# A change to a kernel

A Trainium2 kernel in raw Bass. Each change is traced through the code before it is run; then its result is given, and at the end why.

## The inputs

From the reference program:

~~~python
kernel_name = 'mk_recurrent_d1_jaxref_r4_19575c'
_drawn_inputs = setup_inputs
def setup_inputs(seed: int=0):
    np.random.seed(seed)
    _w = jnp.asarray
    def _L0_attn_setup():
        import jax, jax.numpy as jnp
        import numpy as np
        def soft_clamp(x, lo, hi, sharpness):
            c = (hi + lo) / 2.0
            r = (hi - lo) / 2.0
            xn = (x - c) / (r + 1e-08)
            return jnp.tanh(xn * sharpness) / sharpness * r + c
        key = jax.random.key(seed)
        ks = jax.random.split(key, 7)
        B, L, D, N = (2, 512, 256, 16)
        x = jax.random.normal(ks[0], (B, L, D), dtype=jnp.float32)
        Wdt = jax.random.normal(ks[1], (D, D), dtype=jnp.float32) * 0.02
        bdt = jnp.full((D,), -2.0, dtype=jnp.float32)
        WB = jax.random.normal(ks[2], (N, D), dtype=jnp.float32) * (1.0 / np.sqrt(D))
        WC = jax.random.normal(ks[3], (N, D), dtype=jnp.float32) * (1.0 / np.sqrt(D))
        A_log = jax.random.normal(ks[4], (D, N), dtype=jnp.float32) * 0.1
        Dp = jnp.full((D,), 0.1, dtype=jnp.float32)
        return {'x': x, 'Wdt': Wdt, 'bdt': bdt, 'WB': WB, 'WC': WC, 'A_log': A_log, 'Dp': Dp}
    _L0_attn_in = _L0_attn_setup()
    def _L0_ffn_setup():
        import jax, jax.numpy as jnp
        import numpy as np
        import math
        N_EXP = 8
        TOP_K = 2
        CAPACITY_FACTOR = 1.25
        def _capacity(num_tokens):
            cap = math.floor(TOP_K * CAPACITY_FACTOR * num_tokens / N_EXP)
            cap += cap % 2
            return int(cap)
        key = jax.random.key(seed)
        k1, k2, k3, k4 = jax.random.split(key, 4)
        B, C, d = (4, 256, 256)
        x = jax.random.normal(k1, (B, C, d), dtype=jnp.float32)
        w_g = jax.random.normal(k2, (d, N_EXP), dtype=jnp.float32) * 0.02
        c_fc = jax.random.normal(k3, (N_EXP, d, 4 * d), dtype=jnp.float32) * 0.02
        c_proj = jax.random.normal(k4, (N_EXP, 4 * d, d), dtype=jnp.float32) * 0.02
        return {'x': x, 'w_g': w_g, 'c_fc': c_fc, 'c_proj': c_proj}
    _L0_ffn_in = _L0_ffn_setup()
    _d = {'L0_attn_x': _L0_attn_in['x'], 'L0_attn_Wdt': _L0_attn_in['Wdt'], 'L0_attn_bdt': _L0_attn_in['bdt'], 'L0_attn_WB': _L0_attn_in['WB'], 'L0_attn_WC': _L0_attn_in['WC'], 'L0_attn_A_log': _L0_attn_in['A_log'], 'L0_attn_Dp': _L0_attn_in['Dp'], 'L0_ffn_w_g': _L0_ffn_in['w_g'], 'L0_ffn_c_fc': _L0_ffn_in['c_fc'], 'L0_ffn_c_proj': _L0_ffn_in['c_proj']}
    _x0 = _d['L0_attn_x']
    _d['L0_attn_x'] = jax.random.normal(jax.random.fold_in(jax.random.key(seed), 1), (4, 1024, 256), dtype=_x0.dtype)
    del _x0
    return _d
def setup_inputs(seed=0):
    import zlib
    import numpy as np
    out = dict(_drawn_inputs(seed))
    spreads = {'L0_attn_bdt': (-2.0, 0.6), 'L0_attn_Dp': (0.10000000149011612, 0.6)}
    factors = {'L0_attn_Wdt': 8.0, 'L0_attn_A_log': 8.0}
    for name, (base, spread) in spreads.items():
        noise = np.random.default_rng([zlib.crc32(name.encode()), seed]).standard_normal(out[name].shape)
        drawn = base * np.exp(spread * noise) if base else spread * noise
        out[name] = jnp.asarray(drawn.astype(out[name].dtype))
    for name, factor in factors.items():
        out[name] = (out[name] * factor).astype(out[name].dtype)
    return out
~~~

## The kernel

This version passes the check below. Parts that the changes do not touch are left out, as marked.

~~~python
from contextlib import ExitStack
import concourse.bass as bass
from concourse import mybir
NB, NT, D, NS = 4, 1024, 256, 16
NE, CAP, FF = 8, 1280, 1024
P = 128
DH = D // P
TOK = NB * NT
TILES = TOK // P
CH = NT // P
HALF = 64
NHALF = NT // HALF
BLK = 16
NBLK = NT // BLK
BPB = P // BLK
QUAD = 4
QPB = BLK // QUAD
RING = 2 * BLK
SLOTS = NE * CAP
TS = 256
TPE = CAP // TS
SC = SLOTS // P
EC = CAP // P
YPAD = 2 * BLK
FC = FF // P
CLAMP = 20.0
DT_LO, DT_HI, SHARP = 0.001, 0.1, 0.5
DT_C, DT_R = (DT_HI + DT_LO) / 2, (DT_HI - DT_LO) / 2
WIN = 2 * QUAD - 1
NG = NB * DH
BC_BANKS = (4, 0)
Z_BANKS = ((2, 3), (5, 7))
CONSTS = 22
def build(nc, x, wdtT, bdt, wb, wc, a_log, dpar, w_g, c_fc, c_proj, out):
    f32, bf16, i32 = mybir.dt.float32, mybir.dt.bfloat16, mybir.dt.int32
    ALU, ACT, AX = mybir.AluOpType, mybir.ActivationFunctionType, mybir.AxisListType
    ctx = ExitStack()
    span = lambda first, count: slice(first, first + count)
    with ctx:
        def sb(name, shape, dt=f32):
            return ctx.enter_context(nc.sbuf_tensor(name, shape, dt))
        def sem(name):
            return ctx.enter_context(nc.semaphore(name))
        xnd = nc.dram_tensor("xnd", (TOK + P, D), f32, kind="Internal").ap()
        moe = nc.dram_tensor("moe", (2 * TOK + P, D), f32, kind="Internal").ap()
        feed = nc.dram_tensor("feed", (CH, P, 2, NB * DH * P), f32, kind="Internal").ap()
        dx = nc.dram_tensor("dx", (NT + YPAD, NB, D), f32, kind="Internal").ap()
        ys = nc.dram_tensor("ys", (NT + YPAD, NB, D), f32, kind="Internal").ap()
# ... lines 49 to 56 left out
        dtbias = sb("dtbias", [P, 1])
        a16 = sb("a16", [P, DH * NS])
        be = sb("be", [P, NT, 2])
        ccol = sb("ccol", [P, BLK + NT])
        mv = sb("mv", [P, TILES, 2])
        rstd = sb("rstd", [P, TILES])
        wsel = sb("wsel", [P, 2, TILES])
        slot_src = sb("slot_src", [P, SC + EC], i32)
        slot_dst = sb("slot_dst", [P, SC], i32)
        ARENA = 40704
        arena = sb("arena", [P, ARENA])
        at = [0]
        def take(n):
            at[0] += n
            assert at[0] <= ARENA, at[0]
            return arena[:, at[0] - n:at[0]]
        SD = NB * DH * HALF
        tanhb = take(2 * P * HALF).rearrange("p (f s t) -> p f s t", f=2, t=HALF)
        stage = take(2 * 2 * SD).rearrange("p (f w s) -> p f w s", f=2, w=2)
        da = take(RING * P).rearrange("p (t d) -> p t d", d=P)
        ur = take(RING * P).rearrange("p (t d) -> p t d", d=P)
        hr_at = at[0]
        hr = take(RING * P).rearrange("p (t d) -> p t d", d=P)
        win = take(BLK * NG * WIN).rearrange("p (t c g) -> p t c g", g=NG, c=WIN)
        xt = take(DH * TS).rearrange("p (k s) -> p k s", k=DH)
        hid = take(FC * TS).rearrange("p (k s) -> p k s", k=FC)
        yrow = take(2 * D).rearrange("p (c d) -> p c d", c=2)
        wf = sb("wf", [P, DH, FF])[:, :, :]
        wp = sb("wp", [P, FC, D])[:, :, :]
        ysb = take(P)
        xin = take(P)
        dxt = take(P)
        vv = take(P)
        junk = take(2 * P).rearrange("p (f d) -> p f d", f=2)
        junkq = take(2)
        ac = take(2)
        sums = take(2)
        qv = take(1)
        mx = take(1)
        sv = take(RING * 2).rearrange("p (t w) -> p t w", w=2)
        cs = take(2 * BLK).rearrange("p (f t) -> p f t", f=2)
        ring_be = take(RING * 2).rearrange("p (t w) -> p t w", w=2)
        gtail = take(4 * NB * D).rearrange("p (s b d) -> p s b d", s=4, b=NB)
        at2 = [0]
        def lay(n):
            at2[0] += n
            assert at2[0] <= ARENA, at2[0]
            return arena[:, at2[0] - n:at2[0]]
        xnat = lay(TILES * D).rearrange("p (b i d) -> p b i d", b=NB, i=CH)
        xnT = lay(CH * DH * NB * P).rearrange("p (i k b t) -> p i k b t", i=CH, k=DH, b=NB)
        spl = lay(CH * DH * NB * P).rearrange("p (i k m) -> p i k m", i=CH, k=DH)
        rel = lay(2 * DH * NB * P).rearrange("p (f k m) -> p f k m", f=2, k=DH)
        fst = lay(2 * 2 * 2 * SD).rearrange("p (f w s) -> p f w s", f=2, w=2)
        dtc = fst[:, :, 0, :]
        dxc = fst[:, :, 1, :]
        sq = rel[:, 0]
        sqb = lay(P)
        dsb = lay(P)
        dxn = lay(2 * NB * D).rearrange("p (f b d) -> p f b d", f=2, b=NB)
        wdt_sb = lay(DH * D).rearrange("p (k m) -> p k m", k=DH)
        wb_sb = lay(DH * 32).rearrange("p (k m) -> p k m", k=DH)
        wc_sb = lay(DH * 32).rearrange("p (k m) -> p k m", k=DH)
        wg_sb = lay(DH * NE).rearrange("p (k m) -> p k m", k=DH)
        dpb = lay(D)
        bdt_sb = lay(DH)
        stats = lay(2 * NB * 6).rearrange("p (f b s) -> p f b s", f=2, b=NB)
        vare = lay(CH * NB).rearrange("p (i b) -> p i b", i=CH)
        JT = TILES
        lg = lay(NE * JT).rearrange("p (e j) -> p e j", e=NE)
        lgw = lay(NE * JT).rearrange("p (e j) -> p e j", e=NE)
        iom = lay(NE * JT).rearrange("p (e j) -> p e j", e=NE)
        iom_i = lay(NE * JT).bitcast(i32).rearrange("p (e j) -> p e j", e=NE)
        tmp = lay(NE * JT).rearrange("p (e j) -> p e j", e=NE)
        ohb = lay(NE * 2 * JT).rearrange("p (e k j) -> p e k j", e=NE, k=2)
        ohf = lay(NE * 2 * JT).rearrange("p (e k j) -> p e k j", e=NE, k=2)
        rkt = lay(NE * 2 * JT).rearrange("p (e k j) -> p e k j", e=NE, k=2)
# ... lines 133 to 147 left out
        cols_i = lay(P).bitcast(i32)
        cols = lay(P)
        pcol = lay(1)
        acc = lay(SC)
# ... lines 152 to 169 left out
        ps = [ctx.enter_context(nc.psum_tensor(f"ps{i}", [P, 512], f32)) for i in range(8)]
# ... lines 171 to 192 left out
        sq_ready = sem("sq_ready")
        sqb_ready = sem("sqb_ready")
        e_ps = sem("e_ps")
        e_chain = sem("e_chain")
        e_used = sem("e_used")
        dt_ready = sem("dt_ready")
        fst_ready = sem("fst_ready")
# ... lines 200 to 222 left out
        h_ready = sem("h_ready")
        q_ready = sem("q_ready")
        v_ready = sem("v_ready")
        m_ready = sem("m_ready")
        s_ready = sem("s_ready")
        ac_ready = sem("ac_ready")
# ... lines 229 to 275 left out
        QUADS, MOE_QUADS, COMBINE_AT = NT // QUAD, 232, 240
# ... lines 277 to 299 left out
        def _(sp):
# ... lines 301 to 308 left out
            for i in range(CH):
# ... lines 310 to 313 left out
                sp.dma_start(moe[i * NT:(i + 1) * NT, :].rearrange("(r p) d -> p r d", p=P),
                             zeros[:, 0:D].unsqueeze(1).broadcast_to([P, CH, D])).then_inc(moe_zero, 16)
            for i in range(CH):
                sp.wait_ge(fst_ready, i + 1)
# ... lines 318 to 326 left out
            def load_feed(f, chunk):
                sp.dma_start(stage[:, f, 0, :].rearrange("p (g t) -> p g t", t=HALF),
                             feed[chunk, :, 0, :].rearrange("c p (g h t) -> (c p) h g t", h=2, t=HALF)[:, f]).then_inc(stage_in, 16)
                sp.dma_start(stage[:, f, 1, :],
                             feed[chunk, :, 1, :].rearrange("c p (h s) -> (c p) h s", h=2)[:, f]).then_inc(stage_in, 16)
# ... lines 332 to 334 left out
            def load_dx(n, at):
                sp.wait_ge(y_done, n + 1)
                sp.dma_start(dxt, dx[at, :, :].rearrange("t b (k d) -> (t b k) d", k=DH)).then_inc(dx_in, 16)
            def store_y(n, at):
                sp.wait_ge(y_sb, n + 1)
                sp.dma_start(ys[at, :, :].rearrange("t b (k d) -> (t b k) d", k=DH), ysb).then_inc(y_out, 16)
            def load_pair(i):
                for k in range(2):
                    sp.dma_start(pair_in[i % 3][:, k], moe[k * TOK:(k + 1) * TOK, :].rearrange("(b i p) d -> p b i d", p=P, i=CH)[:, :, i, :])\
                        .then_inc(g_in[i % 3], 16)
            for blk in range(NBLK):
                load_dx(blk, span(blk * BLK, BLK))
                if blk in first_up:
                    m = first_up[blk]
# ... lines 349 to 352 left out
                if blk % 4 == 0 and blk + 4 < NBLK:
                    half = blk // 4
                    sp.wait_ge(tanh_done, half + 1)
                    load_feed(1 - half % 2, span((half + 1) // 2, 1))
                store_y(blk, span(blk * BLK, BLK))
                if blk == COMBINE_AT // QPB - 1:
                    sp.wait_ge(ye_out, 32 * NE * TPE)
# ... lines 360 to 384 left out
        def _(pool):
            g = nc.gpsimd
            n = [0]
            def made(ins):
                n[0] += 1
                ins.then_inc(consts, 1)
# ... lines 391 to 426 left out
            for i in range(CH + 3):
# ... lines 428 to 430 left out
                if i >= 3:
                    c = i - 3
                    pool.wait_ge(sp_half, c + 1)
                    g.tensor_tensor(spl[:, c], spl[:, c], rel[:, c % 2], ALU.add).then_inc(sp_ready, 1)
            def time_steps(i):
                pool.wait_ge(th_ready, i + 1)
                if i >= 2:
                    pool.wait_ge(fst_done[i % 2], 16 * (i // 2))
                    pool.wait_ge(fst_ready, i - 1)
                g.tensor_scalar(dtc[:, i % 2], spl[:, i].rearrange("p k m -> p (k m)"), DT_R / SHARP, DT_C, ALU.mult, ALU.add)\
                    .then_inc(dt_ready, 1)
            def moe_rows(n):
                pool.wait_ge(hi_half, n + 1)
                if n >= 2:
                    pool.wait_ge(hot_used, n - 1)
                g.tensor_tensor(hirow[:, n % 2], hihot,
                                rowid.rearrange("p k j -> p (k j)")[:, 8 * n:8 * (n + 1)].unsqueeze(2).broadcast_to([P, 8, SC]),
                                ALU.mult).then_inc(hi_ready, 1)
            time_steps(0)
            g.tensor_scalar(dt0.rearrange("p (g t) -> p g t", t=HALF),
                            spl[:, 0].rearrange("p k (b h t) -> p h (k b) t", b=NB, h=2)[:, 0],
                            DT_R / SHARP, DT_C, ALU.mult, ALU.add).then_inc(dt0_ready, 1)
            for i in range(CH):
                if i + 1 < CH:
                    time_steps(i + 1)
                moe_rows(i)
            def gather(c, rows):
                g.indirect_dma_start(out=xrow[:, c, :], out_offset=None, in_=xnd,
                                     in_offset=bass.IndirectOffsetOnAxis(ap=rows, axis=0)).then_inc(xrow_in, 16)
            def scatter(c, rows):
                g.indirect_dma_start(out=moe, out_offset=bass.IndirectOffsetOnAxis(ap=rows, axis=0),
                                     in_=yrow[:, c, :], in_offset=None).then_inc(ye_out, 16)
            pool.sem_inc(loop_go, 1)
            pool.wait_ge(loop_go, 5)
            g.memset(win, 0.0).then_inc(init_win, 1)
            g.memset(sv, 1.0).then_inc(init_win, 1)
            pool.wait_ge(init_win, 2)
            pool.wait_ge(moe_zero, 16 * CH)
# ... lines 469 to 474 left out
            gather(1, slot_src[:, 1:2])
            def scale_of(slot, count):
                pool.wait_ge(m_ready, count)
                g.tensor_tensor(sv[:, slot, 1:2], mx, neghalf[:, 0:1], ALU.pow).then_inc(s_ready, 1)
            def scaled_c(half, ccols, count, blk):
                pool.wait_ge(s_ready, count)
                pool.wait_ge(win_ready, max(1, blk - 1))
                g.tensor_tensor(cs[:, blk % 2], ccols, sv[:, half * BLK:(half + 1) * BLK, 1], ALU.mult).then_inc(cs_ready, 1)
            for step in range(NT):
                if step in at_step:
# ... lines 485 to 491 left out
                if step in freed_at:
                    pool.wait_ge(ye_out, 32 * (freed_at[step] + 1))
                scale_of((step - 1) % RING, step + 1 + BLK)
                if step % BLK == 0:
                    scaled_c(1 - step // BLK % 2, ccol[:, span(step, BLK)], step + 1 + BLK, step // BLK + 1)
                if step in freed_at:
                    pool.sem_inc(yrow_free, 1)
                if step in at_step:
# ... lines 500 to 502 left out
                    else:
                        scatter(c, slot_dst[:, 2 * i + c:2 * i + c + 1])
            scale_of(RING - 1, NT + 1 + BLK)
            scaled_c(1, ccol[:, NT:NT + BLK], NT + 1 + BLK, NBLK + 1)
        @block.vector
        def _(dve):
            v = nc.vector
            links = [0]
            def link(ins):
                links[0] += 1
                ins.then_inc(stat_chain, 1)
                dve.wait_ge(stat_chain, links[0])
            mvt = mv[:, :, :].rearrange("p (b i) s -> p b i s", b=NB)
            def statistics(i):
                dve.wait_ge(ld_x[i], 16)
                for b in range(NB):
                    last = v.bn_stats(out=stats[:, i % 2, b, :], in_=xnat[:, b, i, :])
                link(last)
                for b in range(NB):
                    last = v.bn_aggr(out=mvt[:, b, i, :], in_=stats[:, i % 2, b, :])
                link(last)
                v.tensor_scalar(vare[:, i, :], mvt[:, :, i, 1], 1e-5, None, ALU.add).then_inc(stat_ready, 1)
            def normalize(i):
                dve.wait_ge(rstd_ready, i + 1)
                for b in range(NB):
                    j = b * CH + i
                    last = v.tensor_scalar(xnat[:, b, i, :], xnat[:, b, i, :], mv[:, j, 0:1], rstd[:, j:j + 1],
                                           ALU.subtract, ALU.mult)
                last.then_inc(xn_ready, 1)
                dve.wait_ge(xn_ready, i + 1)
                if i == 0:
                    dve.wait_ge(ld_d, 16)
                if i >= 2:
                    dve.wait_ge(dx_done[i % 2], 16 * (i // 2))
                v.tensor_tensor(dxn[:, i % 2, :, :], xnat[:, :, i, :], dpb.unsqueeze(1).broadcast_to([P, NB, D]),
                                ALU.mult).then_inc(dxn_ready, 1)
            statistics(0)
            for i in range(CH):
# ... lines 541 to 544 left out
            dve.wait_ge(a_exp, 1)
            v.tensor_scalar(a16[:, :], alog, -1.0 / 16.0, None, ALU.mult).then_inc(a_ready, 1)
            hops = [0]
            def hop(ins):
                hops[0] += 1
                ins.then_inc(rt_chain, 1)
                dve.wait_ge(rt_chain, hops[0])
            dve.wait_ge(lg_ps, 1)
            hop(v.tensor_copy(iom, iom_i))
            hop(v.tensor_copy(rowid, rowid_i))
            hop(v.tensor_copy(cols, cols_i))
            hop(v.tensor_scalar(pcol, rowid[:, 0, 0:1], float(2 * TOK), None, ALU.add))
            hop(v.tensor_copy(lg, ps[6][:, 0:NE * JT].rearrange("p (j e) -> p e j", e=NE)))
            for k in range(2):
                cur = lg if k == 0 else lgw
                hop(v.tensor_reduce(out=top[:, k, :], in_=cur.rearrange("p e j -> p j e"), axis=AX.X, op=ALU.max))
                hop(v.tensor_tensor(tmp, cur, top[:, k, :].unsqueeze(1).broadcast_to([P, NE, JT]), ALU.is_equal))
                hop(v.tensor_tensor(tmp, tmp, iom, ALU.mult))
                hop(v.tensor_reduce(out=eix[:, k, :], in_=tmp.rearrange("p e j -> p j e"), axis=AX.X, op=ALU.min))
                hop(v.tensor_tensor(ohf[:, :, k, :], iom, eix[:, k, :].unsqueeze(1).broadcast_to([P, NE, JT]), ALU.is_equal))
                if k == 0:
                    hop(v.scalar_tensor_tensor(lgw, ohf[:, :, 0, :], -3e38, lg, ALU.mult, ALU.add))
            v.tensor_tensor(pw[:, 0, :], top[:, 1, :], top[:, 0, :], ALU.subtract).then_inc(gap_ready, 1)
            v.tensor_copy(ohb, ohf).then_inc(rt_in, 1)
            dve.wait_ge(gap_exp, 1)
            hop(v.tensor_scalar(pw[:, 1, :], pw[:, 3, :], 1.0, None, ALU.add))
            hop(v.reciprocal(pw[:, 2, :], pw[:, 1, :]))
            hop(v.tensor_tensor(pw[:, 3, :], pw[:, 3, :], pw[:, 2, :], ALU.mult))
            dve.wait_ge(rank_ps, 1)
            kj = "p e k j -> p (e k j)"
            hop(v.tensor_copy(tot, ps[6][:, :].rearrange("p (e k j) -> p e k j", e=NE, k=2)))
            hop(v.tensor_tensor_scan(inc.rearrange(kj), keepm.rearrange(kj), tot.rearrange(kj), 0.0, ALU.mult, ALU.add))
            hop(v.tensor_tensor(inc, inc, tot, ALU.subtract))
            hop(v.tensor_tensor(inc, inc, ps[7][:, :].rearrange("p (e k j) -> p e k j", e=NE, k=2), ALU.add))
            hop(v.tensor_tensor(inc, inc, ohf, ALU.mult))
            hop(v.tensor_reduce(out=rank, in_=inc.rearrange("p e k j -> p k j e"), axis=AX.X, op=ALU.add))
            hop(v.tensor_scalar(keep, rank, float(CAP), None, ALU.is_lt))
            hop(v.tensor_copy(rank_i, rank))
            v.tensor_scalar(lo_i, rank_i, P - 1, None, ALU.bitwise_and)
            hop(v.tensor_scalar(hi_i, rank_i, P.bit_length() - 1, None, ALU.logical_shift_right))
            v.tensor_copy(lo, lo_i)
            v.tensor_copy(hi, hi_i)
            hop(v.tensor_scalar(eix, eix, float(NE), float(EC), ALU.add, ALU.mult))
            hop(v.scalar_tensor_tensor(hi, hi, 1.0, eix, ALU.add, ALU.add))
            hop(v.tensor_tensor(hi, hi, keep, ALU.mult))
            v.tensor_scalar(hi, hi, -1.0, None, ALU.add).then_inc(rt_in, 1)
            v.tensor_tensor(wsel[:, :, :], pw[:, 2:4, :], keep, ALU.mult).then_inc(route_ready, 1)
            def one_hot(n):
                def each(a, c):
                    return a.rearrange("p k j -> p (k j)")[:, 8 * n:8 * (n + 1)].unsqueeze(2).broadcast_to([P, 8, c])
                if n >= 2:
                    dve.wait_ge(hot_used, n - 1)
                v.tensor_tensor(lohot[:, n % 2], cols.unsqueeze(1).broadcast_to([P, 8, P]), each(lo, P), ALU.is_equal)\
                    .then_inc(lo_ready, 1)
                if n >= 1:
                    dve.wait_ge(hi_ready, n)
                else:
                    dve.wait_ge(rt_in, 2)
                v.tensor_tensor(hihot, cols[:, 0:SC].unsqueeze(1).broadcast_to([P, 8, SC]), each(hi, SC), ALU.is_equal)\
                    .then_inc(hi_half, 1)
            def norm_of_input(i):
                cols = slice(i * P, (i + 1) * P)
                dve.wait_ge(e_ps, i + 1)
                v.tensor_copy(dsb, ps[5][:, P:2 * P]).then_inc(e_chain, 1)
                dve.wait_ge(e_chain, i + 1)
                v.scalar_tensor_tensor(be[:, cols, 1], ps[5][:, 0:P], 1.0 / CLAMP ** 2, dsb, ALU.mult, ALU.mult).then_inc(e_used, 1)
            dve.wait_ge(bc_sb, CH)
            for i in range(CH):
                dve.wait_ge(dt_ready, i + 1)
                if i >= 2:
                    dve.wait_ge(sq_ready, i - 1)
                    dve.wait_ge(fst_done[i % 2], 16 * (i // 2))
                v.tensor_tensor(dxc[:, i % 2].rearrange("p (t b k) -> p k b t", b=NB, k=DH),
                                dtc[:, i % 2].rearrange("p (k b t) -> p k b t", k=DH, b=NB), xnT[:, i], ALU.mult).then_inc(fst_ready, 1)
                if i >= 1:
                    norm_of_input(i - 1)
                v.tensor_tensor(sqb, be[:, i * P:(i + 1) * P, 0], be[:, i * P:(i + 1) * P, 0], ALU.mult).then_inc(sqb_ready, 1)
                one_hot(i)
            norm_of_input(CH - 1)
            dve.wait_ge(e_used, CH)
            dve.wait_ge(route_ready, 1)
            dve.sem_inc(loop_go, 1)
            dve.wait_ge(hot_used, CH)
            hop(v.tensor_scalar(acc, ps[7][:, 0:SC], float(2 * TOK), None, ALU.add))
            hop(v.tensor_scalar(free, acc, float(2 * TOK), pcol, ALU.is_equal, ALU.mult))
            hop(v.tensor_tensor(acc, acc, free, ALU.add))
            v.tensor_copy(slot_dst[:, :], acc)
            hop(v.tensor_scalar(free, acc, float(TOK), -float(TOK), ALU.is_ge, ALU.mult))
            hop(v.tensor_tensor(free, free, acc, ALU.add))
            v.tensor_copy(slot_src[:, 0:SC], free).then_inc(slots_ready, 1)
            dve.wait_ge(loop_go, 5)
            for s_, c_ in ((T_ready, BLK), (v_ready, BLK), (ac_ready, BLK), (m_ready, BLK), (h_ready, BLK), (q_ready, BLK)):
                dve.sem_inc(s_, c_)
            v.memset(hr, 0.0).then_inc(h_ready, 1)
            v.memset(qv, 1.0).then_inc(q_ready, 1)
            dve.wait_ge(s_ready, BLK)
            dve.wait_ge(u_done, 2)
            for m in range(CH):
                for k in range(P):
                    slot, before = k % RING, (k - 1) % RING
                    now = m * P + (k + 1 + BLK)
                    dve.wait_ge(h_ready, now)
                    v.tensor_tensor(vv, hr[:, before, :], da[:, slot, :], ALU.mult).then_inc(v_ready, 1)
                    dve.wait_ge(q_ready, now)
                    v.tensor_scalar(mx, qv, 1.0, None, ALU.max).then_inc(m_ready, 1)
                    dve.wait_ge(v_ready, now)
                    v.tensor_tensor_reduce(out=junk[:, 0, :], in0=vv, in1=ur[:, slot, :], scale=2.0, scalar=0.0,
                                           op0=ALU.mult, op1=ALU.add, accum_out=ac[:, 1:2])
                    if k % QUAD == QUAD - 1:
                        dve.wait_ge(u_done, m * (P // QUAD) + (k // QUAD + 3))
                    elif k % BLK == 0:
                        dve.wait_ge(y_done, m * BPB + (k // BLK + 2))
                    v.tensor_tensor_reduce(out=junk[:, 1, :], in0=vv, in1=vv, scale=1.0, scalar=0.0,
                                           op0=ALU.mult, op1=ALU.add, accum_out=ac[:, 0:1]).then_inc(ac_ready, 1)
                    dve.wait_ge(m_ready, now)
                    v.reciprocal(sv[:, before, 0:1], mx)
                    dve.wait_ge(ac_ready, now)
                    v.tensor_reduce(out=sums, in_=ac.unsqueeze(2).broadcast_to([P, 2, 32]), axis=AX.X, op=ALU.add,
                                    apply_transpose=True).then_inc(T_ready, 1)
                    dve.wait_ge(s_ready, now)
                    v.scalar_tensor_tensor(hr[:, slot, :], vv, sv[:, before, 1:2], ur[:, slot, :], ALU.mult, ALU.add)\
                        .then_inc(h_ready, 1)
                    dve.wait_ge(T_ready, now)
                    v.tensor_tensor_reduce(out=junkq, in0=sums, in1=sv[:, before, :], scale=1.0 / CLAMP ** 2, scalar=ring_be[:, slot, 1:2],
                                           op0=ALU.mult, op1=ALU.add, accum_out=qv).then_inc(q_ready, 1)
            dve.wait_ge(q_ready, NT + 1 + BLK)
            v.tensor_scalar(mx, qv, 1.0, None, ALU.max).then_inc(m_ready, 1)
            def gated(i):
                dve.wait_ge(y_in[i], 16)
                dve.wait_ge(silu_done, 2 * (i + 1))
                v.tensor_tensor(yl[:, i], yl[:, i], gate[i], ALU.mult).then_inc(f_mul, 1)
            def onto_input(i):
                dve.wait_ge(x_in[i], 16)
                dve.wait_ge(f_mul, i + 1)
                v.tensor_tensor(xl[:, i], xl[:, i], yl[:, i], ALU.add).then_inc(o_ready, 1)
            gated(0)
            for i in range(CH - 1):
                if i + 1 < CH - 1:
                    gated(i + 1)
                onto_input(i)
            gated(CH - 1)
            onto_input(CH - 1)
        @block.scalar
        def _(act):
            a = nc.scalar
            links = [0]
            def link(ins):
                links[0] += 1
                ins.then_inc(act_chain, 1)
                act.wait_ge(act_chain, links[0])
            act.dma_start(dpb, dpar.rearrange("(a d) -> a d", a=1).broadcast_to([P, D])).then_inc(ld_d, 16)
            act.dma_start(wb_sb, wb.rearrange("(k p) m -> p k m", p=P)).then_inc(ld_w, 16)
            act.dma_start(wc_sb, wc.rearrange("(k p) m -> p k m", p=P)).then_inc(ld_w, 16)
            act.dma_start(wg_sb, w_g.rearrange("(k p) m -> p k m", p=P)).then_inc(ld_w, 16)
            act.dma_start(alog.rearrange("p (k n) -> p k n", k=DH), a_log.rearrange("(k p) n -> p k n", p=P)).then_inc(ld_v, 16)
            act.dma_start(bdt_sb, bdt.rearrange("(k p) -> p k", p=P), allow_slow_non_contiguous=True).then_inc(ld_v, 16)
            act.wait_ge(ld_v, 32)
            act.wait_ge(consts, CONSTS)
            a.activation(alog, alog, ACT.Tanh, scale=0.1).then_inc(a_tanh, 1)
            act.wait_ge(a_tanh, 1)
            a.activation(alog, alog, ACT.Exp, scale=10.0).then_inc(a_exp, 1)
            a.preload_act_table_set("natural_log_exp_and_others")
            def turned(i):
                act.wait_ge(xt_ps, i + 1)
                for k in range(DH):
                    last = a.activation(xnT[:, i, k].rearrange("p b t -> p (b t)"), ps[k][:, :], ACT.Copy)
                last.then_inc(xt_sb, 1)
            turned(0)
            for i in range(CH):
                if i + 1 < CH:
                    turned(i + 1)
                act.wait_ge(z_ps, i + 1)
                if i >= 2:
                    act.wait_ge(sp_ready, i - 1)
                for k in range(DH):
                    a.activation(rel[:, i % 2, k, :], ps[Z_BANKS[i % 2][k]][:, :], ACT.Relu, bias=bdt_sb[:, k:k + 1])
                    last = a.activation(spl[:, i, k, :], ps[Z_BANKS[i % 2][k]][:, :], ACT.Abs, bias=bdt_sb[:, k:k + 1])
                last.then_inc(z_used, 1)
                act.wait_ge(z_used, i + 1)
                link(a.activation(spl[:, i], spl[:, i], ACT.Exp, scale=-1.0))
                a.activation(spl[:, i], spl[:, i], ACT.Ln, bias=1.0).then_inc(sp_half, 1)
            def soft_clamp(i):
                act.wait_ge(sp_ready, i + 1)
                a.activation(spl[:, i], spl[:, i], ACT.Tanh, bias=dtbias[:, :], scale=SHARP / (DT_R + 1e-8)).then_inc(th_ready, 1)
            def tanh_ops(f, first, count, dt_=None):
                src = (stage[:, f, 0, :] if dt_ is None else dt_).rearrange("p (k b t) -> p b k t", b=NB, k=DH)
                dst = tanhb[:, f, :, :].rearrange("p (b k n) t -> p b k n t", b=NB, k=DH)
                for c in range(first, first + count):
                    k, n_ = divmod(c, NS)
                    last = a.activation(dst[:, :, k, n_, :], src[:, :, k, :], ACT.Tanh, scale=a16[:, c:c + 1])
                return last
            def decay_ops(f):
                for c in range(4):
                    flat = tanhb[:, f, c * 32:(c + 1) * 32, :].rearrange("p s t -> p (s t)")
                    last = a.activation(flat, flat, ACT.Exp, scale=16.0)
                return last
            for i in range(CH):
                act.wait_ge(bc_ps, i + 1)
                a.activation(be[:, i * P:(i + 1) * P, 0], ps[BC_BANKS[i % 2]][:, 0:P], ACT.Copy)
                a.activation(ccol[:, BLK + i * P:BLK + (i + 1) * P], ps[BC_BANKS[i % 2]][:, P:2 * P], ACT.Copy).then_inc(bc_sb, 1)
                if i < 3:
                    soft_clamp(i)
                elif i == 3:
                    act.wait_ge(gap_ready, 1)
                    a.activation(pw[:, 3, :], pw[:, 0, :], ACT.Exp).then_inc(gap_exp, 1)
            for i in range(CH):
                if i + 3 < CH:
                    soft_clamp(i + 3)
                act.wait_ge(fst_ready, i + 1)
                if i == 0:
                    act.wait_ge(sp_ready, CH)
                if i >= 1:
                    act.wait_ge(e_ps, i)
                a.activation(sq.rearrange("p k (b t) -> p k b t", b=NB), dxc[:, i % 2].rearrange("p (t b k) -> p k b t", b=NB, k=DH),
                             ACT.Square).then_inc(sq_ready, 1)
                if i == 0:
                    act.wait_ge(xn_out, 16 * CH)
                    act.wait_ge(dxn_ready, CH)
                    act.wait_ge(a_ready, 1)
                    act.wait_ge(dt0_ready, 1)
                last = tanh_ops(0, 4 * i, 4, dt0)
            last.then_inc(tanh_done, 1)
            act.wait_ge(sq_ready, CH)
            act.wait_ge(tanh_done, 1)
            decay_ops(0).then_inc(decay_ready, 1)
            act.sem_inc(loop_go, 1)
            act.wait_ge(loop_go, 5)
            act.sem_inc(da_done, 2)
            act.sem_inc(u_done, 1)
            act.sem_inc(gelu_done, 2)
            act.sem_inc(ye_sb, 1)
            act.sem_inc(yrow_free, 1)
            def inputs_out_of_psum(n):
                act.wait_ge(x_ps, n + 1)
                a.activation(xin, ps[3][:, P:2 * P], ACT.Copy).then_inc(x_sb, 1)
            inputs_out_of_psum(0)
            def windows(n):
                act.wait_ge(cs_ready, n)
                act.wait_ge(y_done, n + 1)
                for c in range(NG):
                    last = a.activation(win[:, :, QUAD - 1, c], cs[:, n % 2], ACT.Copy, scale=winmask[:, c:c + 1])
                last.then_inc(win_ready, 1)
            def y_out_of_psum(n):
                act.wait_ge(y_done, n + 2)
                act.wait_ge(y_out, n * 16 + 1)
                a.activation(ysb, ps[3][:, 0:P], ACT.Copy).then_inc(y_sb, 1)
            def weights_of(n):
                if n >= 2:
                    act.wait_ge(comb_ps, n - 1)
                for w in range(4):
                    col = (n % 2 * 2 + w // 2) * CH + n // 2
                    last = a.activation(diag[n % 2][:, w, :], ident[:, :], ACT.Copy, scale=wsel[:, w % 2, col:col + 1])
                last.then_inc(dg_ready, 1)
            def gate_of(n):
                act.wait_ge(comb_ps, n + 1)
                a.activation(gate[n // 2][:, n % 2 * 2:n % 2 * 2 + 2, :].rearrange("p b d -> p (b d)"), ps[4 + n % 2][:, :],
                             ACT.Silu).then_inc(silu_done, 1)
            for blk in range(NBLK):
                half, f = blk % 2, blk // 4 % 2
                act.wait_ge(q_ready, blk * BLK + 1)
                a.activation(ring_be[:, half * BLK:(half + 1) * BLK, :], be[:, span(blk * BLK, BLK), :],
                             ACT.Copy).then_inc(be_stage, 1)
                for q in range(QPB):
                    t = half * BLK + q * QUAD
                    quad = blk * QPB + q
                    if q == 0 and blk > 0:
                        windows(blk)
                    if q == 1:
                        y_out_of_psum(blk)
                    act.wait_ge(ta_ps, quad + 2)
                    a.activation(da[:, t:t + QUAD, :].rearrange("p t d -> p (t d)"), ps[q % 2][:, :], ACT.Copy)\
                        .then_inc(da_done, 1)
                    if q == 0:
                        act.wait_ge(be_stage, blk + 1)
                    act.wait_ge(tu_ps, quad + 1)
                    for j in range(QUAD):
                        last = a.activation(ur[:, t + j, :], ps[2][:, j * P:(j + 1) * P], ACT.Copy,
                                            scale=ring_be[:, t + j, 0:1])
                    last.then_inc(u_done, 1)
                    for kind, i, j, _ in by_quad[quad]:
                        if kind == "up":
                            if j == 0:
                                act.wait_ge(mm2_ps, i * 2 + 1)
                            act.wait_ge(mm1_ps, i * FC // 2 + j + 2)
                            a.activation(hid[:, 2 * j:2 * j + 2, :].rearrange("p c s -> p (c s)"), ps[4 + j % 2][:, :],
                                         ACT.Gelu).then_inc(gelu_done, 1)
                        elif kind == "turn":
                            act.wait_ge(xt_tp, i + 1)
                            a.activation(xt.rearrange("p k s -> p (k s)"), ps[6][:, :], ACT.Copy).then_inc(xt_in, 1)
                        elif j == 1:
                            act.wait_ge(mm2_ps, i * 2 + 3)
                            act.wait_ge(yrow_free, i + 1)
                            a.activation(yrow.rearrange("p c d -> p (c d)"), ps[7][:, :], ACT.Copy).then_inc(ye_sb, 1)
                    if quad == COMBINE_AT:
                        act.wait_ge(ye_out, 32 * NE * TPE)
                        act.wait_ge(mm2_ps, NE * TPE * 2 + 1)
                    if quad >= COMBINE_AT:
                        weights_of(quad - COMBINE_AT)
                    if quad > COMBINE_AT:
                        gate_of(quad - COMBINE_AT - 1)
                    if q == QPB - 1 and blk + 1 < NBLK:
                        inputs_out_of_psum(blk + 1)
                    if blk + 4 < NBLK:
                        if blk % 4 == 0 and q == 0:
                            act.wait_ge(stage_in, 32 * (blk // 4 + 2))
                            act.wait_ge(ta_ps, blk // 4 * (HALF // QUAD) + 1)
                        last = tanh_ops(1 - f, 2 * (QPB * (blk % 4) + q), 2)
                if blk % 4 == 3 and blk + 4 < NBLK:
                    last.then_inc(tanh_done, 1)
                    act.wait_ge(tanh_done, blk // 4 + 2)
                    decay_ops(1 - f).then_inc(decay_ready, 1)
            gate_of(NT // QUAD - COMBINE_AT - 1)
# ... lines 857 to 861 left out
        def _(pe):
# ... lines 863 to 865 left out
            def turn(i):
                pe.wait_ge(xn_ready, i + 1)
                if i >= 1:
                    pe.wait_ge(xt_sb, i)
                for k in range(DH):
                    for b in range(NB):
                        last = t.transpose(ps[k][:, b * P:(b + 1) * P], xnat[:, b, i, k * P:(k + 1) * P], ident[:, :])
                last.then_inc(xt_ps, 1)
# ... lines 874 to 892 left out
            def b_and_c(i):
                if i >= 2:
                    pe.wait_ge(bc_sb, i - 1)
                for w, sbw in enumerate((wb_sb, wc_sb)):
                    for b in range(NB):
                        for k in range(DH):
                            last = t.matmul(ps[BC_BANKS[i % 2]][32 * b:32 * b + 32, w * P:(w + 1) * P], sbw[:, k, :], xnT[:, i, k, b, :],
                                            start=k == 0, stop=k == DH - 1)
                last.then_inc(bc_ps, 1)
# ... lines 902 to 910 left out
            def slots(n):
                pe.wait_ge(lo_ready, n + 1)
                pe.wait_ge(hi_ready, n + 1)
                for c in range(8):
                    last = t.matmul(ps[7][:, 0:SC], lohot[:, n % 2, c, :], hirow[:, n % 2, c, :],
                                    start=n == 0 and c == 0, stop=n == CH - 1 and c == 7)
                last.then_inc(hot_used, 1)
            for i in range(CH):
                pe.wait_ge(sq_ready, i + 1)
                if i >= 1:
                    pe.wait_ge(e_used, i)
                for b in range(NB):
                    for k in range(DH):
                        t.matmul(ps[5][32 * b:32 * b + 32, 0:P], ones[:, 0:32], sq[:, k, b * P:(b + 1) * P],
                                 start=k == 0, stop=k == DH - 1)
                pe.wait_ge(sqb_ready, i + 1)
                t.matmul(ps[5][:, P:2 * P], bsum[:, :], sqb, start=True, stop=True).then_inc(e_ps, 1)
                if i >= 1:
                    slots(i - 1)
# ... lines 930 to 938 left out
            def turn_rows():
                for k in range(DH):
                    for c in range(2):
                        last = t.transpose(ps[6][:, k * TS + c * P:k * TS + (c + 1) * P], xrow[:, c, k * P:(k + 1) * P], ident[:, :])
                return last
            def turn_inputs(f, block_):
                c = block_ * P
                return t.transpose(ps[3][:, P:2 * P], stage[:, f, 1, c:c + P], ident[:, :])
            pe.wait_ge(stage_in, 32)
            turn_inputs(0, 0).then_inc(x_ps, 1)
            def output(n, count, half):
                pe.wait_ge(win_ready, n + 1)
                pe.wait_ge(h_ready, count)
                pe.wait_ge(dx_in, (n + 1) * 16)
                t.matmul(ps[3][:, 0:P], ident[:, :], dxt, start=True, stop=False)
                for j in range(QUAD):
                    for c in range(QPB):
                        step = c * QUAD + j
                        last = t.matmul(ps[3][32 * c:32 * c + 32, 0:P],
                                        win[:, step, QUAD - 1 - j:2 * QUAD - 1 - j, :].rearrange("p c g -> p (c g)"),
                                        hr[:, half * BLK + step, :], start=False, stop=j == QUAD - 1)
                last.then_inc(y_done, 1)
            def combine(n):
# ... lines 962 to 1029 left out
def kernel(**inputs):
# ... lines 1031 to 1034 left out
    def state_columns(w):
        wt = _np.transpose(w)
        return _np.ascontiguousarray(_np.concatenate([wt] * DH, axis=1))
    laid = {
        "x": inputs["L0_attn_x"],
# ... lines 1040 to 1051 left out
    for name, a in laid.items():
        a = _np.ascontiguousarray(a)
        arrays[f"in_{name}"] = a
        args.append(nc.dram_tensor(f"in_{name}", a.shape, _mybir.dt.from_np(a.dtype), kind="ExternalInput").ap())
    out = nc.dram_tensor("out_0", (NB, NT, D), _mybir.dt.float32, kind="ExternalOutput").ap()
# ... lines 1057 to 1060 left out
~~~

## The check

Each version is built for the chip and then run in the instruction-level simulator with its race detector on. The run must end, and the outputs must be finite and agree with the reference within bounds. A version can fail by a data race, a semaphore race, a deadlock, NaN or inf, wrong values, a read of memory that it has not written, or a refusal by the build. The simulator fills memory that was never written with NaN and refuses most reads of bytes that still belong to an earlier tile.

## Change 1, to the kernel above

~~~diff
--- before.py
+++ after.py
@@ -88,14 +88,13 @@
         dxt = take(P)
         vv = take(P)
         junk = take(2 * P).rearrange("p (f d) -> p f d", f=2)
-        junkq = take(2)
+        horner = take(2)
+        qv = horner[:, 1:2]
         ac = take(2)
-        sums = take(2)
-        qv = take(1)
         mx = take(1)
         sv = take(RING * 2).rearrange("p (t w) -> p t w", w=2)
         cs = take(2 * BLK).rearrange("p (f t) -> p f t", f=2)
-        ring_be = take(RING * 2).rearrange("p (t w) -> p t w", w=2)
+        terms = take(RING * 4).rearrange("p (t w) -> p t w", w=4)
         gtail = take(4 * NB * D).rearrange("p (s b d) -> p s b d", s=4, b=NB)
         at2 = [0]
         def lay(n):
@@ -607,7 +606,7 @@
                 dve.wait_ge(e_ps, i + 1)
                 v.tensor_copy(dsb, ps[5][:, P:2 * P]).then_inc(e_chain, 1)
                 dve.wait_ge(e_chain, i + 1)
-                v.scalar_tensor_tensor(be[:, cols, 1], ps[5][:, 0:P], 1.0 / CLAMP ** 2, dsb, ALU.mult, ALU.mult).then_inc(e_used, 1)
+                v.scalar_tensor_tensor(be[:, cols, 0], ps[5][:, 0:P], 1.0 / CLAMP ** 2, dsb, ALU.mult, ALU.mult).then_inc(e_used, 1)
             dve.wait_ge(bc_sb, CH)
             for i in range(CH):
                 dve.wait_ge(dt_ready, i + 1)
@@ -648,25 +647,23 @@
                     dve.wait_ge(q_ready, now)
                     v.tensor_scalar(mx, qv, 1.0, None, ALU.max).then_inc(m_ready, 1)
                     dve.wait_ge(v_ready, now)
-                    v.tensor_tensor_reduce(out=junk[:, 0, :], in0=vv, in1=ur[:, slot, :], scale=2.0, scalar=0.0,
+                    v.tensor_tensor_reduce(out=junk[:, 0, :], in0=vv, in1=ur[:, slot, :], scale=2.0 / CLAMP ** 2, scalar=0.0,
                                            op0=ALU.mult, op1=ALU.add, accum_out=ac[:, 1:2])
                     if k % QUAD == QUAD - 1:
                         dve.wait_ge(u_done, m * (P // QUAD) + (k // QUAD + 3))
                     elif k % BLK == 0:
                         dve.wait_ge(y_done, m * BPB + (k // BLK + 2))
-                    v.tensor_tensor_reduce(out=junk[:, 1, :], in0=vv, in1=vv, scale=1.0, scalar=0.0,
+                    v.tensor_tensor_reduce(out=junk[:, 1, :], in0=vv, in1=vv, scale=1.0 / CLAMP ** 2, scalar=0.0,
                                            op0=ALU.mult, op1=ALU.add, accum_out=ac[:, 0:1]).then_inc(ac_ready, 1)
-                    dve.wait_ge(m_ready, now)
-                    v.reciprocal(sv[:, before, 0:1], mx)
                     dve.wait_ge(ac_ready, now)
-                    v.tensor_reduce(out=sums, in_=ac.unsqueeze(2).broadcast_to([P, 2, 32]), axis=AX.X, op=ALU.add,
+                    v.tensor_reduce(out=terms[:, slot, 0:2], in_=ac.unsqueeze(2).broadcast_to([P, 2, 32]), axis=AX.X, op=ALU.add,
                                     apply_transpose=True).then_inc(T_ready, 1)
                     dve.wait_ge(s_ready, now)
                     v.scalar_tensor_tensor(hr[:, slot, :], vv, sv[:, before, 1:2], ur[:, slot, :], ALU.mult, ALU.add)\
                         .then_inc(h_ready, 1)
                     dve.wait_ge(T_ready, now)
-                    v.tensor_tensor_reduce(out=junkq, in0=sums, in1=sv[:, before, :], scale=1.0 / CLAMP ** 2, scalar=ring_be[:, slot, 1:2],
-                                           op0=ALU.mult, op1=ALU.add, accum_out=qv).then_inc(q_ready, 1)
+                    v.tensor_tensor_scan(horner, sv[:, before, 1:2].broadcast_to([P, 2]), terms[:, slot, 1:3], terms[:, slot, 0:1],
+                                         ALU.mult, ALU.add).then_inc(q_ready, 1)
             dve.wait_ge(q_ready, NT + 1 + BLK)
             v.tensor_scalar(mx, qv, 1.0, None, ALU.max).then_inc(m_ready, 1)
             def gated(i):
@@ -802,7 +799,7 @@
             for blk in range(NBLK):
                 half, f = blk % 2, blk // 4 % 2
                 act.wait_ge(q_ready, blk * BLK + 1)
-                a.activation(ring_be[:, half * BLK:(half + 1) * BLK, :], be[:, span(blk * BLK, BLK), :],
+                a.activation(terms[:, half * BLK:(half + 1) * BLK, 2:4], be[:, span(blk * BLK, BLK), :],
                              ACT.Copy).then_inc(be_stage, 1)
                 for q in range(QPB):
                     t = half * BLK + q * QUAD
@@ -819,7 +816,7 @@
                     act.wait_ge(tu_ps, quad + 1)
                     for j in range(QUAD):
                         last = a.activation(ur[:, t + j, :], ps[2][:, j * P:(j + 1) * P], ACT.Copy,
-                                            scale=ring_be[:, t + j, 0:1])
+                                            scale=terms[:, t + j, 3:4])
                     last.then_inc(u_done, 1)
                     for kind, i, j, _ in by_quad[quad]:
                         if kind == "up":
~~~

### Trace

1. The hunks, in order.
   - Layout: `junkq`, `sums`, `qv` and `ring_be` go. `horner` (2 words) and `terms` (RING x 4) come in, and `qv` becomes `horner[:, 1:2]`.
   - `norm_of_input`: the output moves from `be[:, cols, 1]` to `be[:, cols, 0]`.
   - Main loop: 1/CLAMP² moves into both reductions. The `m_ready` wait and the `reciprocal` go. The transposing reduce writes `terms[:, slot, 0:2]`. A scan into `horner` replaces the final `tensor_tensor_reduce`.
   - ACT staging: `be` is copied into `terms[..., 2:4]`.
   - ACT `ur`: the scale becomes `terms[:, t + j, 3:4]`.

2. Space. Before, `junkq` 2 + `sums` 2 + `qv` 1 + `ring_be` 64 = 69 words. After, `horner` 2 + `terms` 32 x 4 = 128, so 130. Growth is 61 words, or 244 bytes. `take` asserts the total; part of the other layout is left out, so the total cannot be formed. The growth is small.

3. Algebra of the scan. The initial value is `terms[:, slot, 0:1]`, which holds |vv|²/CLAMP² after the transposing reduce. data0 is s = `sv[:, before, 1:2]` twice. data1 is `terms[:, slot, 1:3]`, the cross term and then column 2. Element 0 is |vv|²·s + cross; element 1 is (|vv|²·s + cross)·s + column 2. The old form was |vv|²·(1/mx) + cross·s + norm, with s = mx^-0.5 by the pool's `pow`. The two agree provided column 2 holds the norm. `qv` is element 1, the last one, so the right cell is used.

4. Removed wait: can `mx` now be overwritten too soon? DVE writes `mx` at step k and the pool reads it in `scale_of`, which ends with `s_ready`. DVE still runs `dve.wait_ge(s_ready, now)` before `hr`. The next write of `mx` comes after that, and also after `q_ready`. With the reciprocal gone, no DVE read of `mx` remains. `sv[..., 0]` has no reader left in the printed code. That closes.

5. Staging timing for `terms`. `q_ready` starts at 16 from `sem_inc` plus 1 from the memset of `qv`, and reaches 18 + k after step k. Block 0 needs 1 and writes slots 0..15. Block 1 needs 17 and writes slots 16..31. Block 2 needs 33, which step 15 supplies, and it rewrites slots 0..15 after their last scan. The last block, 63, needs 1009; step 991 gives 18 + 991 = 1009, and that step ends block 61. The ring is safe. DVE's reduce writes columns 0:2 and ACT writes 2:4, which are disjoint words. The scan's read of column 2 comes after `u_done` waits, whose increments follow `act.wait_ge(be_stage, blk + 1)`.

6. DVE-internal order: the reduce writes `terms[:, slot, 0:2]` with `T_ready`, and the scan follows `dve.wait_ge(T_ready, now)`. `horner` is rewritten each step; its reader, `tensor_scalar(mx, qv, ...)`, increments `m_ready`. No DVE wait on `m_ready` remains, but the pool waits `m_ready` before `s_ready`, and DVE waits `s_ready` before the scan, so the read is finished by then.

7. Which column of `be` holds what? The staging copies columns 0,1 into `terms` 2,3. The scan wants the norm in column 2, so in `be` column 0; `norm_of_input` now writes it there. The `ur` scale wants B in column 3, so in `be` column 1. Who writes `be[..., 1]`? The old writer was `norm_of_input`, now moved. The B copy is `a.activation(be[:, i * P:(i + 1) * P, 0], ps[BC_BANKS[i % 2]][:, 0:P], ACT.Copy)`, in a region no hunk touches. It still targets column 0. `sqb` also still squares `be[..., 0]`. So nothing printed writes `be[..., 1]`, and `be` is a tensor of its own, `sb("be", [P, NT, 2])`, not part of `arena`, so no earlier setup data lies in it.

8. Does column 0 at least stay consistent in setup? For i = 0, `sqb` reads `be[:, 0:128, 0]` = B and raises `sqb_ready`. The PE matmul then raises `e_ps` to 1. At i = 1 `norm_of_input(0)` waits `e_ps` >= 1 and overwrites columns 0..127 with the norm, after `sqb` has been read. At the end `norm_of_input(7)` waits `e_ps` >= 8. The ACT writes were all ordered by `dve.wait_ge(bc_sb, CH)`. No race arises; B is simply lost, and the norm is correct.

9. Following the missing column forward: after `loop_go`, block 0 runs `a.activation(terms[:, 0:16, 2:4], be[:, 0:16, :], ACT.Copy)`. It reads `be[:, 0:16, 1]`, which was never written, so the simulator holds NaN there. If the copy itself is let through, `terms[..., 3]` is NaN, and `ur[:, 0..3, :]` = PSUM x NaN, so `ur` is all NaN. Then `hr`, the cross term and `q` become NaN at step 0. This happens on every schedule.

10. Could a left-out line fill `be` column 1? The diff does not alter any such line, and the unmodified kernel had no need of one because both columns were fully written. The printed code shows none.

11. Build legality, briefly: the scan takes SBUF operands on DVE, with data0 a stride-0 free-dim broadcast of a [P, 1] column and the initial value a per-partition pointer. All start at partition 0, so the Trainium skill's rule on starting two SBUF inputs in the same quadrant is met. All are 4-byte aligned fp32.

12. Weighing. The loop rewrite, the ring timing and the removed wait hold. The swap of the `be` columns was done in `norm_of_input`, the staging consumer and the scan, but not in the B copy or in `sqb`. The first thing met is the block 0 staging copy reading never-written bytes of `be[..., 1]`; NaN downstream is its consequence. The forecast is a refusal for a read of unwritten memory, with NaN as the alternative report of the same fault.

Verdict before the run: it reads memory that it has not written, or goes out of bounds (chance of passing: 3 in 100).

### Result

The version read memory that it had not written, or went out of bounds.

~~~text
RuntimeError: Attempt to read data for sbuf tensor be (id: 16) accessed memory that's partially uninitialized
~~~

## Trying a fix

Step 7 found it: the message's `be` is the tensor whose column 1 has no printed writer; step 9 names the staging copy as reader. The B copy must write column 1, and `sqb` must square that column; reverting `norm_of_input` alone would swap the scan's and `ur`'s operands.

~~~diff
--- before.py
+++ after.py
@@ -618,5 +618,5 @@
                 if i >= 1:
                     norm_of_input(i - 1)
-                v.tensor_tensor(sqb, be[:, i * P:(i + 1) * P, 0], be[:, i * P:(i + 1) * P, 0], ALU.mult).then_inc(sqb_ready, 1)
+                v.tensor_tensor(sqb, be[:, i * P:(i + 1) * P, 1], be[:, i * P:(i + 1) * P, 1], ALU.mult).then_inc(sqb_ready, 1)
                 one_hot(i)
             norm_of_input(CH - 1)
@@ -738,5 +738,5 @@
             for i in range(CH):
                 act.wait_ge(bc_ps, i + 1)
-                a.activation(be[:, i * P:(i + 1) * P, 0], ps[BC_BANKS[i % 2]][:, 0:P], ACT.Copy)
+                a.activation(be[:, i * P:(i + 1) * P, 1], ps[BC_BANKS[i % 2]][:, 0:P], ACT.Copy)
                 a.activation(ccol[:, BLK + i * P:BLK + (i + 1) * P], ps[BC_BANKS[i % 2]][:, P:2 * P], ACT.Copy).then_inc(bc_sb, 1)
                 if i < 3:
~~~

Both columns of `be` are now written for all 1024 time steps: the norm in 0, B in 1, as the scan and the `ur` scale expect. No count or size changes, and the run had already got past the space assert. What remains is a loop fault hidden by the early stop, in the scan's operands or its order after `s_ready` and `T_ready`; the trace supports both, so a pass is likely. Chance of passing: 91 in 100.

The patched version passed the check.

The run confirms that, with both edits, `be` is fully written before it is read, and that the scan and its order after `s_ready` and `T_ready` hold in the simulator; the patched version was not run on a chip. It cures the fault, gives up no part of the change and adds no wait. Neither edit was run alone. By the code, moving the B copy without `sqb` would leave `sqb` at i = 0 reading an unwritten column 0.

## Why change 1 failed

The code decides this case: every reader and writer of a column must agree on its index, and a swap is complete only when all of them move. Before the change, the B copy, `sqb` and the `ur` scale agreed on column 0 of the pair, and `norm_of_input` and the loop's last reduction on column 1.

A chip would meet the fault too (not run): by the code, `ur` would be scaled by whatever lay in column 1 instead of B.

The trace in hindsight. The forecast was right. Step 7 decided it by asking who writes `be[..., 1]`; step 9 carried that to the staging copy, though the message names no instruction. Step 2 is too cautious: `take` counts in `at`, apart from the other layout's `at2`, and the printed `take` calls sum to 39720 words before and 39781 after, under the 40704 of `ARENA`. The recounts of 69 and 130 words, of 244 bytes, and of 1009 with step 991 at the end of block 61 hold. Step 10 rests partly on left-out lines; the message supports it. The first result settles that the checker stops at the read, before the NaN of step 9 spreads. The passing run of the patched version gives simulator support to the scan, the ring timing and the removed `m_ready` wait.

To carry over. When a change swaps two columns of a shared buffer, list every writer and reader of each column, including those in setup code that no hunk touches, and check that each reader still finds the value it expects, written before the read.
